# A change to a kernel

A Trainium2 kernel in raw Bass. Each change is traced through the code before it is run; then its result is given, and at the end why.

## The inputs

From the reference program:

~~~python
kernel_name = 'mk_vit_tower_cls_d1_tok_img768_r4_731d1c'
~~~

The reference program's inputs, by name, type and shape:

~~~text
x: float32 [32, 64, 64, 3]
cls_tok: float32 [1, 1, 192]
L0_tok_W0: float32 [192, 192]
L0_tok_b0: float32 [192]
L0_tok_W1: float32 [768, 192]
L0_tok_b1: float32 [192]
L0_tok_W2: float32 [3072, 192]
L0_tok_b2: float32 [192]
L0_attn_Wq: float32 [192, 512]
L0_attn_Wk: float32 [192, 512]
L0_attn_Wv: float32 [192, 768]
L0_attn_Wrk: float32 [32, 512]
L0_attn_r_w_bias: float32 [8, 64]
L0_attn_r_r_bias: float32 [8, 64]
L0_attn_Wo: float32 [768, 192]
L0_attn_bo: float32 [192]
L0_ffn_in_weight: float32 [768, 192]
L0_ffn_in_bias: float32 [768]
L0_ffn_out_weight: float32 [768, 192]
~~~

## The kernel

This version passes the check below. Parts that the changes do not touch are left out, as marked.

~~~python
from contextlib import ExitStack
import numpy as np
import concourse.bass as bass
from concourse import mybir
F32 = mybir.dt.float32
F32R = mybir.dt.float32r
ALU = mybir.AluOpType
ACT = mybir.ActivationFunctionType
AX = mybir.AxisListType
B, IMG, CH = 32, 64, 3
D = 192
H, KD, VD, RF = 8, 64, 96, 32
OC = H * VD // 128
HID = 768
PATCHES = (8, 16, 32)
GRIDS = tuple(IMG // p for p in PATCHES)
FIRST_TOKEN = (1, 1 + GRIDS[0] ** 2, 1 + GRIDS[0] ** 2 + GRIDS[1] ** 2)
T = FIRST_TOKEN[2] + GRIDS[2] ** 2
EPS = 1e-5
QSCALE = KD ** -0.5
KC = 2
DK = D // KC
G = 4
NQ = B // G
NT = G * T
TILE = 114
TILES = [(j * TILE, min(TILE, NT - j * TILE)) for j in range(-(-NT // TILE))]
HH = H // 2
HALVES = 2 * G
HT = HH * T
J = 4
RG = -(-T // J)
RWIN = 2 * T - 1
OQ = OC // 2 * 4
RBATCH = 4
RBATCHES = -(-RG // RBATCH)
HB = H * G
QM = H * KD // 128
MH = HID // 128
PIX = PATCHES[0] ** 2 * CH
SUB = (PATCHES[2] // PATCHES[0]) ** 2
NB = B * GRIDS[2] ** 2
FINE = GRIDS[0] ** 2
TOK_TILES = ([("fine", i) for i in range(8, 16)] + [("mid", t) for t in range(4)] + [("large", 0)]
             + [("fine", i) for i in range(8)])
TOK_SIZE = {"fine": 0, "mid": 1, "large": 2}
LATE = 5 * G
FIRST_MID, LARGE = TOK_TILES.index(("mid", 0)), TOK_TILES.index(("large", 0))
KA, KB = 128, D - 128
WQ, WK, WV, WIN = 0, H * KD, 2 * H * KD, 2 * H * KD + H * VD
WCOLS = WIN + HID
RING = 4
PRE_ORDER = ([("xt", k) for k in range(KC)] + [("qk", m) for m in range(4)] + [("qk", 4), ("u", 0), ("qk", 5), ("u", 1)]
             + [("rel", r) for r in range(RBATCHES)] + [("qk", m) for m in range(6, 2 * QM)]
             + [("v", n) for n in range(2 * G)])
PRE_N = {use: n for n, use in enumerate(PRE_ORDER)}
PRE_USES = len(PRE_ORDER)
POST_WO, POST_XT, POST_UP, POST_DOWN = 0, 3, 5, 5 + MH
POST_USES = POST_DOWN + 3
LAG_SUMS, LAG_PROBS, LAG_VALUES = 1, 2, 3
GELU_SLOT = 6
PLAN = {
    (0, 0): [("v", 0), ("norm1", 0)],
    (0, 1): [("v", 1)],
    (0, 2): [("norm1", 1)],
    (1, 0): [("v", 2)],
    (1, 1): [("v", 3), ("xt", 0)],
    (2, 0): [("qk", 0), ("qk", 1)],
    (2, 1): [("qk", 2), ("qk", 3)],
    (2, 2): [("qk", 4), ("u", 0)],
    (3, 0): [("qk", 5), ("u", 1)],
    (3, 1): [("wo", 0)],
    (4, 0): [("wo", 1)],
    (4, 1): [("rel", 0), ("rel", 1)],
    (4, 2): [("wo", 2), ("norm2", 0)],
    (5, 0): [("rel", 2), ("rel", 3), ("norm2", 1)],
    (5, 1): [("rel", 4), ("rel", 5), ("bias", 0)],
    (5, 2): [("x2t", 0)],
    (6, 0): [("qk", 6)],
    (6, 1): [("up", 0), ("up", 1)],
    (6, 2): [("up", 2), ("up", 3)],
    (7, 0): [("up", 4), ("up", 5), ("qk", 7)],
    (7, 1): [("down", 0), ("down", 1)],
    (7, 2): [("down", 2)],
}
TAIL_WO = {0: 0, 2: 1}
OF_POST = ("wo", "norm2", "x2t", "up", "down")
assert PRE_N["qk", QM - 1] % 2 == PRE_N["u", 0] % 2 == PRE_N["u", 1] % 2 != PRE_N["rel", 0] % 2
assert PRE_USES % 2 == 0 and POST_USES % 2 == 0
def positional_windows():
    nb = RF // 2
    rate = np.exp(np.log(T + 1) / nb).astype(np.float32)
    widths = rate ** np.arange(1, nb + 1, dtype=np.float32) - np.float32(1)
    pos = np.arange(RWIN)[None, :] - np.arange(J)[:, None] - (T - 1)
    inside = (widths[None, :, None] > np.abs(pos)[:, None, :]).astype(np.float32)
    signed = np.sign(pos)[:, None, :] * inside
    return np.concatenate([inside, signed], axis=1).reshape(J * RF, RWIN).astype(np.float32)
def build(nc, ins, out):
    with ExitStack() as ctx:
        def sb(name, shape, dtype=F32):
            return ctx.enter_context(nc.sbuf_tensor(name, shape, dtype))
        def psum(name):
            return ctx.enter_context(nc.psum_tensor(name, [128, 512], F32))
        def sem(name):
            return ctx.enter_context(nc.semaphore(name))
# ... lines 106 to 119 left out
        windows = sb("windows", [J * RF, RWIN])
# ... lines 121 to 126 left out
        v_sb = arena_v[:, :].rearrange("p (r i h v) -> p r i h v", r=2, i=G, h=H)
        w_tok2 = arena_v[0:DK, 0:KC * SUB * D].rearrange("p (k s d) -> p k s d", k=KC, s=SUB)
        arena_r = sb("arena_r", [128, 2 * HB * T])
        rel_sb = arena_r[:, :].rearrange("p (r n t) -> p r n t", r=2, n=HB)
        pix = arena_r[0:DK, 0:KC * SUB * NB].rearrange("p (k s n) -> p k s n", k=KC, s=SUB)
        k_sb = sb("k_sb", [128, 2, QM, NT])
        arena_k = k_sb[:, :, :, :].rearrange("p r m n -> p (r m n)")
        w_tok0 = arena_k[0:DK, 0:KC * D].rearrange("p (k d) -> p k d", k=KC)
        w_tok1 = arena_k[0:DK, KC * D:5 * KC * D].rearrange("p (k s d) -> p k s d", k=KC, s=4)
        arena_p = sb("arena_p", [128, max(3 * RING * HT, len(TOK_TILES) * D)])
        tok_sb = arena_p[:, 0:len(TOK_TILES) * D].rearrange("p (r d) -> p r d", r=len(TOK_TILES))
        hid = sb("hid", [128, MH, NT])
        pix_rest = hid[0:DK, :, :].rearrange("p m n -> p (m n)")[:, 0:KC * (B - LATE) * FINE].rearrange(
            "p (k n) -> p k n", k=KC)
        h_in = sb("h_in", [128, 2, 3, D])
        h_bo = sb("h_bo", [128, 2, 3, D])
        ln1_stats = sb("ln1_stats", [128, 3, 6])
        ln1_mv = sb("ln1_mv", [128, 3, 2])
        ln1_rstd = sb("ln1_rstd", [128, 3])
        xn = sb("xn", [128, 3, D])
        x_hi = sb("x_hi", [128, NT], F32R)
        x_lo = sb("x_lo", [128, NT], F32R)
        x_b = sb("x_b", [128, NT], F32R)
        q_sb = sb("q_sb", [128, 2, QM, NT])
        u_diag = sb("u_diag", [J * RF, J, H, G, RG])
        pix_late = u_diag[0:DK].rearrange("p j h i g -> p (j h i g)")[:, 0:KC * LATE * FINE].rearrange(
            "p (k n) -> p k n", k=KC)
        st_sb = sb("st_sb", [T, 2, HH, T])
        smax = sb("smax", [T, 2, HH])
        shifted = sb("shifted", [T, 2, HH, T])
        prob, probn, pt_sb = (arena_p[0:T, i * RING * HT:(i + 1) * RING * HT].rearrange(
            "p (r h t) -> p r h t", r=RING, h=HH) for i in range(3))
        psums = sb("psums", [T, RING, HH])
        precip = sb("precip", [T, RING, HH])
        arena_o = sb("arena_o", [128, WCOLS])
        ot_sb = arena_o[:, 0:OC * NT].rearrange("p (c n) -> p c n", c=OC)
        w_a_raw = arena_o[:, 0:WCOLS]
        w_b_raw = q_sb[:, :, :, :].rearrange("p r m n -> p (r m n)")[:, 0:WCOLS]
        h1 = sb("h1", [128, 3, D])
        ln2_stats = sb("ln2_stats", [128, 3, 6])
        ln2_mv = sb("ln2_mv", [128, 3, 2])
# ... lines 168 to 174 left out
        pt_ps, ot_ps = psum("pt_ps"), psum("ot_ps")
        pre_ps = [psum("pre_ps0"), psum("pre_ps1")]
        post_ps = [psum("post_ps0"), psum("post_ps1")]
        tok_ps = [pre_ps[0], pre_ps[1], post_ps[0], post_ps[1], s_ps[0], ot_ps]
        h_dram = nc.dram_tensor("h_scratch", (B, T, D), F32, kind="Internal").ap()
        h_rows = h_dram.rearrange("b t d -> (b t) d")
# ... lines 181 to 202 left out
        pre_full = [sem("pre_full0"), sem("pre_full1")]
        pre_evac = [sem("pre_evac0"), sem("pre_evac1")]
# ... lines 205 to 219 left out
        def wait(eng, s, value):
            if isinstance(value, int) and value <= 0:
                return
            eng.wait_ge(s, value)
        def pre_count(q, n):
            return q * (PRE_USES // 2) + (n // 2 + 1)
        def post_count(q, n):
            return q * (POST_USES // 2) + (n // 2 + 1)
        def lagged(q, par, slot, lag):
            if slot >= lag:
                return None if isinstance(q, int) and q == NQ else (q, par, slot - lag, q * HALVES + (slot - lag))
            if isinstance(q, int) and q == 0:
                return None
            k = slot - lag + HALVES
            return (q - 1, 1 - par, k, q * HALVES + (slot - lag))
        def image(where):
            q, _, k, _ = where
            return q * G + k // 2, k % 2
        def ring(where):
            return where[2] % RING
        def dense(work, q, par, slot, part, pre, post):
            for kind, n in PLAN.get((slot, part), ()):
                if kind not in work:
                    continue
                if kind == "v":
                    work[kind](q, par, n)
                elif kind in OF_POST and post:
                    work[kind](q - 1, 1 - par, n)
                elif kind not in OF_POST and pre:
                    work[kind](q + 1, 1 - par, n)
        def rel_copies(par, r):
            bank = pre_ps[PRE_N["rel", r] % 2]
            first = r * RBATCH
            whole = min(RBATCH, T // J - first)
            pairs = [(rel_sb[0:T, par, :, J * first:J * (first + whole)].rearrange("p n (g j) -> p n g j", j=J),
                      bank[0:T, 0:whole * J * HB].rearrange("p (g j n) -> p n g j", g=whole, j=J))]
            if first + whole < min(first + RBATCH, RG):
                js = T - J * (first + whole)
                pairs.append((rel_sb[0:T, par, :, J * (first + whole):T],
                              bank[0:T, whole * J * HB:(whole * J + js) * HB].rearrange("p (j n) -> p n j", j=js)))
            return pairs
        def passes(eng, iteration, tail):
            iteration(0, 0, pre=True, post=False)
            with eng.Fori(1, NQ - 1, 2) as q:
                iteration(q, 1, pre=True, post=True)
                iteration(q + 1, 0, pre=True, post=True)
            iteration(NQ - 1, 1, pre=False, post=True)
            tail(NQ, 0)
        @block.sync
        def _(sp):
            def load_weights(name, c0, c1):
                sp.dma_start(w_a_raw[:, c0:c1], ins["w_a"][:, c0:c1]).then_inc(ld[name], 16)
                sp.dma_start(w_b_raw[:, c0:c1], ins["w_b"][:, c0:c1]).then_inc(ld[name], 16)
            sp.dma_start(w_tok0, ins["w0"]).then_inc(ld["w0"], 16)
            sp.dma_start(pix_rest, ins["pix_fine"][:, :, LATE * FINE:]).then_inc(ld["fine"], 16)
            sp.dma_start(b_tok[:, :, :], ins["b_tok"]).then_inc(ld["btok"], 16)
            sp.dma_start(pix_late, ins["pix_fine"][:, :, 0:LATE * FINE]).then_inc(ld["late"], 16)
            sp.dma_start(w_tok1, ins["w1"]).then_inc(ld["w1"], 16)
            for k in range(KC):
                sp.dma_start(pix[:, k], ins["pix"][:, k]).then_inc(ld["pix"], 16)
            for k in range(KC):
                sp.dma_start(w_tok2[:, k], ins["w2"][:, k]).then_inc(ld["w2"], 16)
            sp.dma_start(w_rkt[:, :, :], ins["w_rkt"]).then_inc(ld["u"], 16)
            sp.dma_start(rr_bias[:, :], ins["rr_bias"]).then_inc(ld["u"], 16)
            sp.dma_start(rw_bias[:, :], ins["rw_bias"]).then_inc(ld["rwb"], 16)
            sp.dma_start(ident[:, :], ins["ident"]).then_inc(ld["const"], 16)
            sp.dma_start(windows[:, :], ins["windows"]).then_inc(ld["const"], 16)
            sp.dma_start(b_o[:, :], ins["b_o"]).then_inc(ld["const"], 16)
            load_weights("qk", WQ, WV)
# ... lines 289 to 293 left out
            def load_quad(q, par):
                wait(sp, ln1_step, (q - 1) * 9)
                wait(sp, hbo_done, q - 1)
                for j, (t0, rows) in enumerate(TILES):
                    sp.dma_start(h_in[0:rows, par, j, :],
                                 h_rows[bass.ds(q * NT + t0, rows), :]).then_inc(h_ld[par], 16)
            def store_quad(q):
                for j, (t0, rows) in enumerate(TILES):
                    sp.wait_ge(post_evac[(POST_DOWN + j) % 2], post_count(q, POST_DOWN + j))
                    sp.dma_start(out_rows[bass.ds(q * NT + t0, rows), :],
                                 y_sb[0:rows, j, :]).then_inc(y_out, 16)
# ... lines 305 to 323 left out
        def _(pool):
# ... lines 325 to 331 left out
            def split(name, c0, c1, step):
                pool.wait_ge(ld[name], 32)
                nc.gpsimd.tensor_copy(w_hi[:, c0:c1], w_a_raw[:, c0:c1]).then_inc(w_split, 1)
                nc.gpsimd.tensor_copy(w_bhi[:, c0:c1], w_b_raw[:, c0:c1]).then_inc(w_split, 1)
                pool.wait_ge(w_split, step + 1)
                nc.gpsimd.tensor_tensor(w_lo[:, c0:c1], w_a_raw[:, c0:c1], w_hi[:, c0:c1].bitcast(F32),
                                        ALU.subtract).then_inc(w_split, 1)
                pool.wait_ge(w_split, step + 2)
                nc.gpsimd.tensor_tensor(w_blo[:, c0:c1], w_b_raw[:, c0:c1], w_bhi[:, c0:c1].bitcast(F32),
                                        ALU.subtract).then_inc(w_split, 1)
            def bias(q, par, _):
                pool.wait_ge(h_ld[par], (q - par) * 24 + 48)
                wait(pool, post_evac[0], post_count(q - 2, POST_WO + 2))
                wait(pool, post_evac[1], post_count(q - 2, POST_WO + 1))
                nc.gpsimd.tensor_tensor(h_bo[:, par], h_in[:, par],
                                        b_o[:, :].unsqueeze(1).to_broadcast([128, 3, D]),
                                        ALU.add).then_inc(hbo_done, 1)
            def rstd(q, step, rstd_step, mv, out):
                pool.wait_ge(step, q * 9 + 6)
                nc.gpsimd.tensor_tensor(out[:, :], mv[:, :, 1], eps[:, :], ALU.add).then_inc(rstd_step, 1)
                pool.wait_ge(rstd_step, 2 * q + 1)
                nc.gpsimd.tensor_tensor(out[:, :], out[:, :], neg_half[:, :], ALU.pow).then_inc(rstd_step, 1)
            def normalize(where):
                if where is None:
                    return
                a, buf = where[3], ring(where)
                pool.wait_ge(recip_done, a + 1)
                wait(pool, pt_full, a - RING + 1)
                nc.gpsimd.tensor_tensor(probn[:, buf], prob[:, buf],
                                        precip[:, buf].unsqueeze(2).to_broadcast([T, HH, T]),
                                        ALU.mult).then_inc(probn_done, 1)
# ... lines 363 to 367 left out
            def iteration(q, par, pre, post):
                for slot in range(HALVES):
                    dense(work, q, par, slot, 0, pre, post)
                    dense(work, q, par, slot, 1, pre, post)
                    normalize(lagged(q, par, slot, LAG_SUMS))
                    dense(work, q, par, slot, 2, pre, post)
            def tail(q, par):
                for slot in range(LAG_SUMS):
                    normalize(lagged(q, par, slot, LAG_SUMS))
                work["norm2"](q - 1, 1 - par, 0)
# ... lines 378 to 380 left out
            pool.wait_ge(tok_mm, len(TOK_TILES))
            nc.gpsimd.memset(u_diag[:, :, :, :, :], 0.0).then_inc(cleared, 1)
            pool.wait_ge(ld["const"], 48)
            bias(0, 0, 0)
# ... lines 385 to 387 left out
        def _(pe):
            def bias_products():
                pe.wait_ge(ld["u"], 32)
                pe.wait_ge(diff_done, 1)
                for j in range(J):
                    for h in range(H):
                        p = KD * (h % 2)
                        bank = (s_ps[1], pt_ps)[h % 2]
                        last = nc.tensor.matmul(bank[j * RF:(j + 1) * RF, h // 2:h // 2 + 1],
                                                w_rkt[p:p + KD, h // 2, :], r_diff[p:p + KD, h // 2:h // 2 + 1],
                                                start=True, stop=True)
                last.then_inc(u_mm, 1)
            for i, (kind, t) in enumerate(TOK_TILES):
# ... lines 401 to 424 left out
                last.then_inc(tok_mm, 1)
            def pre_use(q, n):
                wait(pe, pre_evac[n % 2], q * (PRE_USES // 2) + n // 2)
                return pre_ps[n % 2]
            def xt(q, par, _):
                pe.wait_ge(ln1_step, (q + 1) * 9)
                banks = [pre_use(q, PRE_N["xt", k]) for k in range(KC)]
                for k, (row, rows) in enumerate(((0, KA), (KA, KB))):
                    bank = banks[k]
                    for j, (t0, tokens) in enumerate(TILES):
                        last = nc.tensor.transpose(bank[0:rows, t0:t0 + tokens], xn[0:tokens, j, row:row + rows],
                                                   ident[0:tokens, 0:tokens])
                    last.then_inc(pre_full[PRE_N["xt", k] % 2], 1)
            def qk(q, par, m):
                n = PRE_N["qk", m]
                c = WQ + m * 128
                bank = pre_use(q, n)
                if m == 0:
                    for k in range(KC):
                        pe.wait_ge(pre_evac[PRE_N["xt", k] % 2], pre_count(q, PRE_N["xt", k]))
                passes_of = [(w_hi, x_hi), (w_hi, x_lo), (w_lo, x_hi), (w_bhi, x_b), (w_blo, x_b)]
                for i, (w, x) in enumerate(passes_of):
                    last = nc.tensor.matmul(bank[:, 0:NT], w[:, c:c + 128], x[:, :], start=(i == 0),
                                            stop=(i == len(passes_of) - 1))
                last.then_inc(pre_full[n % 2], 1)
            def v(q, par, img):
                tok = slice(img * T, (img + 1) * T)
                passes_of = [(x_hi, w_hi), (x_hi, w_lo), (x_lo, w_hi), (x_b, w_bhi), (x_b, w_blo)]
                for half in range(2):
                    n = PRE_N["v", 2 * img + half]
                    bank = pre_use(q, n)
                    c = WV + half * HH * VD
                    for i, (x, w) in enumerate(passes_of):
                        last = nc.tensor.matmul(bank[0:T, 0:HH * VD], x[:, tok], w[:, c:c + HH * VD],
                                                start=(i == 0), stop=(i == len(passes_of) - 1))
                    last.then_inc(pre_full[n % 2], 1)
            def u(q, par, half):
                n = PRE_N["u", half]
                bank = pre_use(q, n)
                m = QM - 2
                pe.wait_ge(pre_evac[PRE_N["qk", m] % 2], pre_count(q, PRE_N["qk", m]))
                nc.tensor.ldweights(zeros_bf[:, :], tile_position=(0, 0))
                p = KD * half
                for hh in range(HH):
                    for j in range(J):
                        count = len(range(j, T, J))
                        o = bank[j * RF:(j + 1) * RF, hh * G * RG:(hh + 1) * G * RG]
                        o = o.rearrange("p (i g) -> p i g", i=G)[:, :, 0:count]
                        qj = q_sb[p:p + KD, par, hh, :].rearrange("p (i t) -> p i t", i=G)[:, :, j::J]
                        last = nc.tensor.matmul(o, w_rkt[p:p + KD, hh, :], qj, start=True, stop=True)
                last.then_inc(pre_full[n % 2], 1)
            def rel(q, par, r):
                n = PRE_N["rel", r]
                bank = pre_use(q, n)
                if r == 0:
                    pe.wait_ge(pre_evac[PRE_N["u", 1] % 2], pre_count(q, PRE_N["u", 1]))
                for g in range(r * RBATCH, min((r + 1) * RBATCH, RG)):
                    js = min(J, T - g * J)
                    c = (g - r * RBATCH) * J * HB
                    last = nc.tensor.matmul(bank[0:T, c:c + js * HB], windows[:, T - 1 - J * g:2 * T - 1 - J * g],
                                            u_diag[:, 0:js, :, :, g].rearrange("p j h i -> p j (h i)"),
                                            start=True, stop=True)
                last.then_inc(pre_full[n % 2], 1)
            def content(where):
                if where is None or where[2] % 2:
                    return
                q, par, k, _ = where
                img, n = k // 2, image(where)[0]
                if k == 0:
                    for m in (2 * QM - 2, 2 * QM - 1):
                        pe.wait_ge(pre_evac[PRE_N["qk", m] % 2], pre_count(q, PRE_N["qk", m]))
                for half in range(2):
                    wait(pe, s_evac[half], n)
                tok = slice(img * T, (img + 1) * T)
                for hh in range(HH):
                    for half in range(2):
                        p = KD * half
                        last = nc.tensor.matmul(s_ps[half][0:T, hh * T:(hh + 1) * T], k_sb[p:p + KD, par, hh, tok],
                                                q_sb[p:p + KD, par, hh, tok], start=True, stop=True)
                        if hh == HH - 1:
                            last.then_inc(st_full[half], 1)
            def scores_transpose(where):
                if where is None:
                    return
                n, half = image(where)
                pe.wait_ge(st_evac[half], n + 1)
                for hh in range(HH):
                    last = nc.tensor.transpose(s_ps[half][0:T, hh * T:(hh + 1) * T], st_sb[:, half, hh, :],
                                               ident[0:T, 0:T])
                last.then_inc(s_full[half], 1)
            def probs_transpose(where):
                if where is None:
                    return
                a, buf = where[3], ring(where)
                pe.wait_ge(probn_done, a + 1)
                wait(pe, pt_evac, a)
                for hh in range(HH):
                    last = nc.tensor.transpose(pt_ps[0:T, hh * T:(hh + 1) * T], probn[:, buf, hh, :], ident[0:T, 0:T])
                last.then_inc(pt_full, 1)
            def weighted_values(where):
# ... lines 525 to 528 left out
                if half == 0:
                    for n in (PRE_N["v", 2 * img], PRE_N["v", 2 * img + 1]):
                        pe.wait_ge(pre_evac[n % 2], pre_count(q, n))
                pe.wait_ge(pt_evac, a + 1)
                wait(pe, ot_evac, a)
# ... lines 534 to 540 left out
            def post_use(q, n):
                wait(pe, post_evac[n % 2], q * (POST_USES // 2) + n // 2)
                return post_ps[n % 2]
            def wo(q, par, j):
                t0, rows = TILES[j]
                n = POST_WO + j
                bank = post_use(q, n)
                halves = 2 * (-(-(t0 + rows) // T))
                pe.wait_ge(ot_evac, q * HALVES + halves)
                for c in range(OC):
                    last = nc.tensor.matmul(bank[0:rows, 0:D], ot_sb[:, c, t0:t0 + rows], w_o[:, c, :],
                                            start=(c == 0), stop=(c == OC - 1))
                last.then_inc(post_full[n % 2], 1)
            def x2t(q, par, _):
                pe.wait_ge(ln2_step, (q + 1) * 9)
                banks = [post_use(q, POST_XT + k) for k in range(KC)]
                for k, (row, rows) in enumerate(((0, KA), (KA, KB))):
                    n = POST_XT + k
                    bank = banks[k]
                    for j, (t0, tokens) in enumerate(TILES):
                        last = nc.tensor.transpose(bank[0:rows, t0:t0 + tokens], x2[0:tokens, j, row:row + rows],
                                                   ident[0:tokens, 0:tokens])
                    last.then_inc(post_full[n % 2], 1)
# ... lines 564 to 576 left out
            def down(q, par, j):
# ... lines 578 to 586 left out
                last.then_inc(post_full[n % 2], 1)
            work = {"xt": xt, "qk": qk, "v": v, "u": u, "rel": rel, "wo": wo, "x2t": x2t, "up": up, "down": down}
            def iteration(q, par, pre, post):
                for slot in range(HALVES):
                    content(lagged(q, par, slot, 0))
                    dense(work, q, par, slot, 0, pre, post)
                    scores_transpose(lagged(q, par, slot, 0))
                    dense(work, q, par, slot, 1, pre, post)
                    probs_transpose(lagged(q, par, slot, LAG_PROBS))
                    dense(work, q, par, slot, 2, pre, post)
                    weighted_values(lagged(q, par, slot, LAG_VALUES))
            def tail(q, par):
                for slot in range(LAG_VALUES):
                    if slot < LAG_PROBS:
                        probs_transpose(lagged(q, par, slot, LAG_PROBS))
                    if slot in TAIL_WO:
                        wo(q - 1, 1 - par, TAIL_WO[slot])
                    weighted_values(lagged(q, par, slot, LAG_VALUES))
                wo(q - 1, 1 - par, 2)
                x2t(q - 1, 1 - par, 0)
                for m in range(MH):
                    up(q - 1, 1 - par, m)
                for j in range(3):
                    down(q - 1, 1 - par, j)
            pe.wait_ge(ld["const"], 48)
            pe.wait_ge(cleared, 2)
            xt(0, 0, 0)
            pe.wait_ge(w_split, 4)
            pe.wait_ge(u_ready, 1)
            for kind, n in PRE_ORDER[KC:]:
                if kind != "v":
                    work[kind](0, 0, n)
            pe.wait_ge(w_split, 8)
            for name, count in (("o", 16), ("out", 16)):
                pe.wait_ge(ld[name], count)
            passes(pe, iteration, tail)
        @block.scalar
        def _(act):
            def xt(q, par, _):
                for k, (rows, dst) in enumerate(((KA, x_hi), (KB, x_b))):
                    n = PRE_N["xt", k]
                    act.wait_ge(pre_full[n % 2], pre_count(q, n))
                    nc.scalar.copy(dst[0:rows, :], pre_ps[n % 2][0:rows, 0:NT]).then_inc(x_hi_done, 1)
            def qk(q, par, m):
                if m >= QM:
                    return
                n = PRE_N["qk", m]
                act.wait_ge(pre_full[n % 2], pre_count(q, n))
                nc.scalar.activation(q_sb[:, par, m, :], pre_ps[n % 2][:, 0:NT], ACT.Identity,
                                     bias=rw_bias[:, m:m + 1], scale=QSCALE).then_inc(pre_evac[n % 2], 1)
            def v(q, par, img):
                for half in range(2):
                    n = PRE_N["v", 2 * img + half]
                    act.wait_ge(pre_full[n % 2], pre_count(q, n))
                    nc.scalar.copy(v_sb[0:T, par, img, half * HH:(half + 1) * HH, :],
                                   pre_ps[n % 2][0:T, 0:HH * VD]).then_inc(pre_evac[n % 2], 1)
            def rel(q, par, r):
                if r % 2:
                    return
                n = PRE_N["rel", r]
                act.wait_ge(pre_full[n % 2], pre_count(q, n))
                for o, i in rel_copies(par, r):
                    last = nc.scalar.copy(o, i)
                last.then_inc(pre_evac[n % 2], 1)
            def exponentials(where):
                if where is None:
                    return
                a, (n, half) = where[3], image(where)
                act.wait_ge(s_evac[half], n + 1)
                wait(act, probn_done, a - RING + 1)
                nc.scalar.activation(prob[:, ring(where)], shifted[:, half],
                                     ACT.Exp).then_inc(exp_done, 1)
            def probs_copy(where):
                if where is None:
                    return
                a, buf = where[3], ring(where)
                act.wait_ge(pt_full, a + 1)
                wait(act, ot_full, a - RING + 1)
                nc.scalar.copy(pt_sb[:, buf], pt_ps[0:T, 0:HT]).then_inc(pt_evac, 1)
            def outputs_copy(where):
                if where is None:
                    return
                _, _, k, a = where
                img, half = divmod(k, 2)
                act.wait_ge(ot_full, a + 1)
                c = OC // 2
                nc.scalar.copy(ot_sb[:, half * c:(half + 1) * c, img * T:(img + 1) * T],
                               ot_ps[:, 0:c * T].rearrange("p (c t) -> p c t", c=c)).then_inc(ot_evac, 1)
            def x2t(q, par, _):
                for k, (rows, dst) in enumerate(((KA, x2_hi), (KB, x2_b))):
                    n = POST_XT + k
                    act.wait_ge(post_full[n % 2], post_count(q, n))
                    nc.scalar.copy(dst[0:rows, :], post_ps[n % 2][0:rows, 0:NT]).then_inc(x2_hi_done, 1)
            def up(q, par, m):
                n = POST_UP + m
                act.wait_ge(post_full[n % 2], post_count(q, n))
                nc.scalar.activation(hid[:, m, :], post_ps[n % 2][:, 0:NT], ACT.Gelu,
                                     bias=b_in[:, m:m + 1]).then_inc(post_evac[n % 2], 1)
            work = {"xt": xt, "qk": qk, "v": v, "rel": rel, "x2t": x2t, "up": up}
            def iteration(q, par, pre, post):
                for slot in range(HALVES):
                    dense(work, q, par, slot, 0, pre, post)
                    dense(work, q, par, slot, 1, pre, post)
                    if slot == GELU_SLOT + 1:
                        exponentials(lagged(q, par, slot - 1, 0))
                    if slot != GELU_SLOT:
                        exponentials(lagged(q, par, slot, 0))
                    probs_copy(lagged(q, par, slot, LAG_PROBS))
                    dense(work, q, par, slot, 2, pre, post)
                    outputs_copy(lagged(q, par, slot, LAG_VALUES))
            def tail(q, par):
                for slot in range(LAG_VALUES):
                    if slot < LAG_PROBS:
                        probs_copy(lagged(q, par, slot, LAG_PROBS))
                    outputs_copy(lagged(q, par, slot, LAG_VALUES))
                x2t(q - 1, 1 - par, 0)
                for m in range(MH):
                    up(q - 1, 1 - par, m)
            for i, (kind, t) in enumerate(TOK_TILES):
                act.wait_ge(tok_add, i + 1)
                size = TOK_SIZE[kind]
                rows = h_dram[:, FIRST_TOKEN[size]:FIRST_TOKEN[size] + GRIDS[size] ** 2, :]
                if kind == "fine":
                    act.dma_start(rows[2 * t:2 * t + 2], tok_sb[:, i, :]).then_inc(
                        first_wr if 2 * t < G else fine_wr, 16)
                elif kind == "mid":
                    rows = rows.rearrange("b (Y y X x) d -> y x Y X b d", Y=2, X=2, y=2)[t // 2, t % 2]
                    for Y in range(2):
                        act.dma_start(rows[Y], tok_sb[64 * Y:64 * Y + 64, i, :]).then_inc(coarse_wr, 16)
                else:
                    act.dma_start(rows.rearrange("b n d -> n b d"), tok_sb[:, i, :]).then_inc(coarse_wr, 16)
            xt(0, 0, 0)
            act.wait_ge(ld["rwb"], 16)
            for kind, n in PRE_ORDER[KC:]:
                if kind in ("qk", "rel"):
                    work[kind](0, 0, n)
            act.wait_ge(ld["bin"], 16)
            act.wait_ge(coarse_wr, 9 * 16)
            act.wait_ge(first_wr, 2 * 16)
            act.wait_ge(fine_wr, 14 * 16)
            passes(act, iteration, tail)
        @block.vector
        def _(dve):
            dve.wait_ge(ld["btok"], 16)
            def add_bias(i):
                dve.wait_ge(tok_mm, i + 1)
                kind = TOK_TILES[i][0]
                nc.vector.tensor_tensor(tok_sb[:, i, :], tok_ps[i % len(tok_ps)][:, 0:D],
                                        b_tok[:, TOK_SIZE[kind], :], ALU.add).then_inc(tok_add, 1)
            def aggregate(q, step, stats, mv):
                dve.wait_ge(step, q * 9 + 3)
                nc.vector.memset(spare[:, :], 0.0)
                for j, (_, rows) in enumerate(TILES):
                    nc.vector.bn_aggr(mv[0:rows, j, :], stats[0:rows, j, :]).then_inc(step, 1)
            def normalize(q, step, rstd_step, src, mv, rstd, dst):
                dve.wait_ge(rstd_step, 2 * (q + 1))
                for j, (_, rows) in enumerate(TILES):
                    nc.vector.tensor_scalar(dst[0:rows, j, :], src[0:rows, j, :], mv[0:rows, j, 0:1],
                                            rstd[0:rows, j:j + 1], ALU.subtract, ALU.mult).then_inc(step, 1)
            def norm1(q, par, part):
                if part == 0:
                    dve.wait_ge(h_ld[par], (q - par) * 24 + 48)
                    for j, (_, rows) in enumerate(TILES):
                        nc.vector.bn_stats(ln1_stats[0:rows, j, :], h_in[0:rows, par, j, :]).then_inc(ln1_step, 1)
                    aggregate(q, ln1_step, ln1_stats, ln1_mv)
                else:
                    normalize(q, ln1_step, ln1_rstd_step, h_in[:, par], ln1_mv, ln1_rstd, xn)
            def xt(q, par, _):
                for k, (src, dst) in enumerate(((x_hi, x_lo[:, :]), (x_b, x_b[KB:2 * KB, :]))):
                    n = PRE_N["xt", k]
                    rows = (KA, KB)[k]
                    dve.wait_ge(x_hi_done, 2 * q + (k + 1))
                    nc.vector.tensor_tensor(dst, pre_ps[n % 2][0:rows, 0:NT], src[0:rows, :].bitcast(F32),
                                            ALU.subtract).then_inc(pre_evac[n % 2], 1)
            def qk(q, par, m):
                if m < QM:
                    return
                n = PRE_N["qk", m]
                dve.wait_ge(pre_full[n % 2], pre_count(q, n))
                nc.vector.tensor_copy(k_sb[:, par, m - QM, :], pre_ps[n % 2][:, 0:NT]).then_inc(pre_evac[n % 2], 1)
            def u(q, par, half):
                n = PRE_N["u", half]
                dve.wait_ge(pre_full[n % 2], pre_count(q, n))
                for j in range(J):
                    count = len(range(j, T, J))
                    rows = slice(j * RF, (j + 1) * RF)
                    heads = slice(half, H, 2)
                    ps = pre_ps[n % 2][rows, 0:HH * G * RG].rearrange("p (h i g) -> p h i g", h=HH, i=G)
                    by_head = u_bias[rows, heads].unsqueeze(2).unsqueeze(3).to_broadcast([RF, HH, G, count])
                    last = nc.vector.tensor_tensor(u_diag[rows, j, heads, :, 0:count], ps[:, :, :, 0:count],
                                                   by_head, ALU.add)
                last.then_inc(pre_evac[n % 2], 1)
            def rel(q, par, r):
                if r % 2 == 0:
                    return
                n = PRE_N["rel", r]
                dve.wait_ge(pre_full[n % 2], pre_count(q, n))
                for o, i in rel_copies(par, r):
                    last = nc.vector.tensor_copy(o, i)
                last.then_inc(pre_evac[n % 2], 1)
            def scores_add(where):
                if where is None or where[2] % 2:
                    return
                q, par, k, _ = where
                img, n = k // 2, image(where)[0]
                if k == 0:
                    for r in (RBATCHES - 2, RBATCHES - 1):
                        dve.wait_ge(pre_evac[PRE_N["rel", r] % 2], pre_count(q, PRE_N["rel", r]))
                for half in range(2):
                    dve.wait_ge(st_full[half], n + 1)
                    rel = rel_sb[0:T, par].rearrange("p (h i) t -> p h i t", i=G)[:, half::2, img, :]
                    nc.vector.tensor_tensor(st_sb[:, half], s_ps[half][0:T, 0:HT].rearrange("p (h t) -> p h t", h=HH),
                                            rel, ALU.add).then_inc(st_evac[half], 1)
            def scores_shift(where):
                if where is None:
                    return
                a, (n, half) = where[3], image(where)
                ps = s_ps[half][0:T, 0:HT].rearrange("p (h t) -> p h t", h=HH)
                dve.wait_ge(s_full[half], n + 1)
                nc.vector.reduce_max(smax[:, half], ps, AX.X).then_inc(max_done, 1)
                dve.wait_ge(max_done, a + 1)
                nc.vector.tensor_tensor(shifted[:, half], ps, smax[:, half].unsqueeze(2).to_broadcast([T, HH, T]),
                                        ALU.subtract).then_inc(s_evac[half], 1)
            def prob_sums(where):
                if where is None:
                    return
                a, buf = where[3], ring(where)
                dve.wait_ge(exp_done, a + 1)
                nc.vector.reduce_sum(psums[:, buf], prob[:, buf], AX.X).then_inc(sum_done, 1)
                dve.wait_ge(sum_done, a + 1)
                nc.vector.reciprocal(precip[:, buf], psums[:, buf]).then_inc(recip_done, 1)
            def wo(q, par, j):
                rows = TILES[j][1]
                n = POST_WO + j
                if j == 0:
                    dve.wait_ge(hbo_done, q + 1)
                dve.wait_ge(post_full[n % 2], post_count(q, n))
                nc.vector.tensor_tensor(h1[0:rows, j, :], post_ps[n % 2][0:rows, 0:D], h_bo[0:rows, par, j, :],
                                        ALU.add).then_inc(post_evac[n % 2], 1)
                dve.wait_ge(post_evac[n % 2], post_count(q, n))
                nc.vector.bn_stats(ln2_stats[0:rows, j, :], h1[0:rows, j, :]).then_inc(ln2_step, 1)
            def norm2(q, par, part):
                if part == 0:
                    aggregate(q, ln2_step, ln2_stats, ln2_mv)
                else:
                    normalize(q, ln2_step, ln2_rstd_step, h1, ln2_mv, ln2_rstd, x2)
            def x2t(q, par, _):
                for k, (src, dst) in enumerate(((x2_hi, x2_lo[:, :]), (x2_b, x2_b[KB:2 * KB, :]))):
                    n = POST_XT + k
                    rows = (KA, KB)[k]
                    dve.wait_ge(x2_hi_done, 2 * q + (k + 1))
                    nc.vector.tensor_tensor(dst, post_ps[n % 2][0:rows, 0:NT], src[0:rows, :].bitcast(F32),
                                            ALU.subtract).then_inc(post_evac[n % 2], 1)
            def down(q, par, j):
                rows = TILES[j][1]
                n = POST_DOWN + j
                if j == 0:
                    wait(dve, y_out, q * 48)
                dve.wait_ge(post_full[n % 2], post_count(q, n))
                nc.vector.tensor_tensor(y_sb[0:rows, j, :], post_ps[n % 2][0:rows, 0:D], h1[0:rows, j, :],
                                        ALU.add).then_inc(post_evac[n % 2], 1)
            work = {"norm1": norm1, "xt": xt, "qk": qk, "u": u, "rel": rel, "wo": wo, "norm2": norm2,
                    "x2t": x2t, "down": down}
            def iteration(q, par, pre, post):
                for slot in range(HALVES):
                    scores_add(lagged(q, par, slot, 0))
                    dense(work, q, par, slot, 0, pre, post)
                    scores_shift(lagged(q, par, slot, 0))
                    dense(work, q, par, slot, 1, pre, post)
                    prob_sums(lagged(q, par, slot, LAG_SUMS))
                    dense(work, q, par, slot, 2, pre, post)
            def tail(q, par):
                for slot in range(LAG_SUMS):
                    prob_sums(lagged(q, par, slot, LAG_SUMS))
                for j in range(3):
                    wo(q - 1, 1 - par, j)
                norm2(q - 1, 1 - par, 0)
                norm2(q - 1, 1 - par, 1)
                x2t(q - 1, 1 - par, 0)
                for j in range(3):
                    down(q - 1, 1 - par, j)
            for i in range(len(TOK_TILES)):
                if i == FIRST_MID:
                    dve.wait_ge(ld["u"], 32)
                    dve.wait_ge(ld["rwb"], 16)
                    nc.vector.tensor_tensor(r_diff[:, :], rr_bias[:, :], rw_bias[:, :],
                                            ALU.subtract).then_inc(diff_done, 1)
                if i == LARGE + 1:
                    dve.wait_ge(u_mm, 1)
                    for half, bank in enumerate((s_ps[1], pt_ps)):
                        last = nc.vector.tensor_copy(u_bias[:, half::2], bank[:, 0:HH])
                    last.then_inc(u_ready, 1)
                add_bias(i)
            dve.wait_ge(cleared, 1)
            norm1(0, 0, 0)
            norm1(0, 0, 1)
            xt(0, 0, 0)
            dve.wait_ge(cleared, 3)
            for kind, n in PRE_ORDER[KC:]:
                if kind != "v":
                    work[kind](0, 0, n)
            passes(dve, iteration, tail)
def kernel(x, cls_tok, L0_tok_W0, L0_tok_b0, L0_tok_W1, L0_tok_b1, L0_tok_W2, L0_tok_b2, L0_attn_Wq, L0_attn_Wk,
           L0_attn_Wv, L0_attn_Wrk, L0_attn_r_w_bias, L0_attn_r_r_bias, L0_attn_Wo, L0_attn_bo, L0_ffn_in_weight,
           L0_ffn_in_bias, L0_ffn_out_weight):
    import concourse.bacc as bacc
    from concourse.bass_utils import run_bass_kernel_spmd
    a = np.asarray
    p = PATCHES[0]
    def chunked(w):
        return a(w).reshape(KC, DK, -1).transpose(1, 0, 2)
    def patch_weight(w, side):
        w = a(w).reshape(side, p, side, p, CH, D).transpose(1, 3, 4, 0, 2, 5)
        return w.reshape(KC, DK, side * side, D).transpose(1, 0, 2, 3)
    pix = a(x).reshape(B, 2, 4, p, 2, 4, p, CH).transpose(3, 6, 7, 2, 5, 1, 4, 0)
    pix_fine = a(x).reshape(B, GRIDS[0], p, GRIDS[0], p, CH).transpose(2, 4, 5, 0, 1, 3)
    wide = np.concatenate([a(L0_attn_Wq), a(L0_attn_Wk), a(L0_attn_Wv), a(L0_ffn_in_weight).T], axis=1)
    b_tok = np.stack([a(L0_tok_b0), a(L0_tok_b1), a(L0_tok_b2)])
    arrays = {
        "pix": pix.reshape(KC, DK, SUB, NB).transpose(1, 0, 2, 3),
        "pix_fine": pix_fine.reshape(KC, DK, B * FINE).transpose(1, 0, 2),
        "cls": np.broadcast_to(a(cls_tok)[0], (B, D)),
        "w0": chunked(L0_tok_W0),
        "w1": patch_weight(L0_tok_W1, 2),
        "w2": patch_weight(L0_tok_W2, 4),
        "b_tok": np.broadcast_to(b_tok[None], (128, 3, D)),
        "w_a": wide[0:KA],
        "w_b": np.concatenate([wide[KA:D], wide[KA:D]]),
        "w_rkt": a(L0_attn_Wrk).reshape(RF, HH, 2, KD).transpose(2, 3, 1, 0).reshape(128, HH, RF),
        "rw_bias": a(L0_attn_r_w_bias).reshape(QM, 128).T,
        "rr_bias": a(L0_attn_r_r_bias).reshape(QM, 128).T,
        "w_o": a(L0_attn_Wo).reshape(HH, 2, VD, D).transpose(1, 0, 2, 3).reshape(OC, 128, D).transpose(1, 0, 2),
        "b_o": np.broadcast_to(a(L0_attn_bo)[None], (128, D)),
        "b_in": a(L0_ffn_in_bias).reshape(MH, 128).T,
        "w_out": a(L0_ffn_out_weight).reshape(MH, 128, D).transpose(1, 0, 2),
        "ident": np.eye(128, dtype=np.float32),
        "windows": positional_windows(),
    }
    nc = bacc.Bacc("TRN2", target_bir_lowering=False, num_devices=1)
    feeds, ins = {}, {}
    for name, value in arrays.items():
        value = np.ascontiguousarray(value)
        feeds[f"in_{name}"] = value
        ins[name] = nc.dram_tensor(f"in_{name}", value.shape, mybir.dt.from_np(value.dtype), kind="ExternalInput").ap()
    out = nc.dram_tensor("out_h", (B, T, D), F32, kind="ExternalOutput").ap()
    build(nc, ins, out)
    result = run_bass_kernel_spmd(nc, [feeds], core_ids=[0])
    return result.results[0]["out_h"]
~~~

## The check

Each version is built for the chip and then run in the instruction-level simulator with its race detector on. The run must end, and the outputs must be finite and agree with the reference within bounds. A version can fail by a data race, a semaphore race, a deadlock, NaN or inf, wrong values, a read of memory that it has not written, or a refusal by the build. The simulator fills memory that was never written with NaN and refuses most reads of bytes that still belong to an earlier tile.

## Change 1, to the kernel above

~~~diff
--- before.py
+++ after.py
@@ -29,12 +29,13 @@
 HALVES = 2 * G
 HT = HH * T
 J = 4
+JP = 2
 RG = -(-T // J)
 RWIN = 2 * T - 1
 OQ = OC // 2 * 4
-RBATCH = 4
+HB = H * G
+RBATCH = 512 // (JP * HB)
 RBATCHES = -(-RG // RBATCH)
-HB = H * G
 QM = H * KD // 128
 MH = HID // 128
 PIX = PATCHES[0] ** 2 * CH
@@ -51,10 +52,12 @@
 WCOLS = WIN + HID
 RING = 4
 PRE_ORDER = ([("xt", k) for k in range(KC)] + [("qk", m) for m in range(4)] + [("qk", 4), ("u", 0), ("qk", 5), ("u", 1)]
-             + [("rel", r) for r in range(RBATCHES)] + [("qk", m) for m in range(6, 2 * QM)]
+             + [("rel", r) for r in range(2 * RBATCHES)] + [("qk", m) for m in range(6, 2 * QM)]
              + [("v", n) for n in range(2 * G)])
 PRE_N = {use: n for n, use in enumerate(PRE_ORDER)}
 PRE_USES = len(PRE_ORDER)
+FIRST_PRE = ([("qk", m) for m in range(5)] + [("u", 0), ("qk", 5), ("u", 1)]
+             + [("rel", r) for r in range(RBATCHES)] + [("qk", 6), ("qk", 7)])
 POST_WO, POST_XT, POST_UP, POST_DOWN = 0, 3, 5, 5 + MH
 POST_USES = POST_DOWN + 3
 LAG_SUMS, LAG_PROBS, LAG_VALUES = 1, 2, 3
@@ -71,10 +74,10 @@
     (3, 0): [("qk", 5), ("u", 1)],
     (3, 1): [("wo", 0)],
     (4, 0): [("wo", 1)],
-    (4, 1): [("rel", 0), ("rel", 1)],
+    (4, 1): [("rel", 0)],
     (4, 2): [("wo", 2), ("norm2", 0)],
-    (5, 0): [("rel", 2), ("rel", 3), ("norm2", 1)],
-    (5, 1): [("rel", 4), ("rel", 5), ("bias", 0)],
+    (5, 0): [("rel", 1), ("norm2", 1)],
+    (5, 1): [("rel", 2), ("bias", 0)],
     (5, 2): [("x2t", 0)],
     (6, 0): [("qk", 6)],
     (6, 1): [("up", 0), ("up", 1)],
@@ -148,8 +151,9 @@
         x_lo = sb("x_lo", [128, NT], F32R)
         x_b = sb("x_b", [128, NT], F32R)
         q_sb = sb("q_sb", [128, 2, QM, NT])
-        u_diag = sb("u_diag", [J * RF, J, H, G, RG])
-        pix_late = u_diag[0:DK].rearrange("p j h i g -> p (j h i g)")[:, 0:KC * LATE * FINE].rearrange(
+        arena_u = sb("arena_u", [J * RF, max(JP * H * G * RG, KC * LATE * FINE)])
+        u_diag = arena_u[:, 0:JP * H * G * RG].rearrange("p (j h i g) -> p j h i g", j=JP, h=H, i=G)
+        pix_late = arena_u[0:DK, 0:KC * LATE * FINE].rearrange(
             "p (k n) -> p k n", k=KC)
         st_sb = sb("st_sb", [T, 2, HH, T])
         smax = sb("smax", [T, 2, HH])
@@ -247,16 +251,16 @@
                     work[kind](q - 1, 1 - par, n)
                 elif kind not in OF_POST and pre:
                     work[kind](q + 1, 1 - par, n)
-        def rel_copies(par, r):
-            bank = pre_ps[PRE_N["rel", r] % 2]
-            first = r * RBATCH
-            whole = min(RBATCH, T // J - first)
-            pairs = [(rel_sb[0:T, par, :, J * first:J * (first + whole)].rearrange("p n (g j) -> p n g j", j=J),
-                      bank[0:T, 0:whole * J * HB].rearrange("p (g j n) -> p n g j", g=whole, j=J))]
-            if first + whole < min(first + RBATCH, RG):
-                js = T - J * (first + whole)
-                pairs.append((rel_sb[0:T, par, :, J * (first + whole):T],
-                              bank[0:T, whole * J * HB:(whole * J + js) * HB].rearrange("p (j n) -> p n j", j=js)))
+        def rel_copies(par, r, pair):
+            bank = pre_ps[PRE_N["rel", 2 * r + pair] % 2]
+            first, j0 = r * RBATCH, JP * pair
+            whole = min(RBATCH, (T - JP - j0) // J + 1 - first)
+            tokens = rel_sb[0:T, par, :, J * first:J * (first + whole)].rearrange("p n (g j) -> p n g j", j=J)
+            pairs = [(tokens[:, :, :, j0:j0 + JP],
+                      bank[0:T, 0:whole * JP * HB].rearrange("p (g j n) -> p n g j", g=whole, j=JP))]
+            t = J * (first + whole) + j0
+            if first + whole < min(first + RBATCH, RG) and t < T:
+                pairs.append((rel_sb[0:T, par, :, t], bank[0:T, whole * JP * HB:whole * JP * HB + HB]))
             return pairs
         def passes(eng, iteration, tail):
             iteration(0, 0, pre=True, post=False)
@@ -474,17 +478,23 @@
                         last = nc.tensor.matmul(o, w_rkt[p:p + KD, hh, :], qj, start=True, stop=True)
                 last.then_inc(pre_full[n % 2], 1)
             def rel(q, par, r):
-                n = PRE_N["rel", r]
-                bank = pre_use(q, n)
                 if r == 0:
                     pe.wait_ge(pre_evac[PRE_N["u", 1] % 2], pre_count(q, PRE_N["u", 1]))
+                banks = [pre_use(q, PRE_N["rel", 2 * r + pair]) for pair in range(2)]
+                last = {}
                 for g in range(r * RBATCH, min((r + 1) * RBATCH, RG)):
-                    js = min(J, T - g * J)
-                    c = (g - r * RBATCH) * J * HB
-                    last = nc.tensor.matmul(bank[0:T, c:c + js * HB], windows[:, T - 1 - J * g:2 * T - 1 - J * g],
-                                            u_diag[:, 0:js, :, :, g].rearrange("p j h i -> p j (h i)"),
-                                            start=True, stop=True)
-                last.then_inc(pre_full[n % 2], 1)
+                    for pair, bank in enumerate(banks):
+                        tokens = min(JP, T - g * J - JP * pair)
+                        if tokens <= 0:
+                            continue
+                        rows = slice(JP * RF * pair, JP * RF * (pair + 1))
+                        c = (g - r * RBATCH) * JP * HB
+                        last[pair] = nc.tensor.matmul(bank[0:T, c:c + tokens * HB],
+                                                      windows[rows, T - 1 - J * g:2 * T - 1 - J * g],
+                                                      u_diag[rows, 0:tokens, :, :, g].rearrange("p j h i -> p j (h i)"),
+                                                      start=True, stop=True)
+                for pair in range(2):
+                    last[pair].then_inc(pre_full[PRE_N["rel", 2 * r + pair] % 2], 1)
             def content(where):
                 if where is None or where[2] % 2:
                     return
@@ -613,9 +623,8 @@
             xt(0, 0, 0)
             pe.wait_ge(w_split, 4)
             pe.wait_ge(u_ready, 1)
-            for kind, n in PRE_ORDER[KC:]:
-                if kind != "v":
-                    work[kind](0, 0, n)
+            for kind, n in FIRST_PRE:
+                work[kind](0, 0, n)
             pe.wait_ge(w_split, 8)
             for name, count in (("o", 16), ("out", 16)):
                 pe.wait_ge(ld[name], count)
@@ -641,11 +650,9 @@
                     nc.scalar.copy(v_sb[0:T, par, img, half * HH:(half + 1) * HH, :],
                                    pre_ps[n % 2][0:T, 0:HH * VD]).then_inc(pre_evac[n % 2], 1)
             def rel(q, par, r):
-                if r % 2:
-                    return
-                n = PRE_N["rel", r]
+                n = PRE_N["rel", 2 * r]
                 act.wait_ge(pre_full[n % 2], pre_count(q, n))
-                for o, i in rel_copies(par, r):
+                for o, i in rel_copies(par, r, 0):
                     last = nc.scalar.copy(o, i)
                 last.then_inc(pre_evac[n % 2], 1)
             def exponentials(where):
@@ -717,7 +724,7 @@
                     act.dma_start(rows.rearrange("b n d -> n b d"), tok_sb[:, i, :]).then_inc(coarse_wr, 16)
             xt(0, 0, 0)
             act.wait_ge(ld["rwb"], 16)
-            for kind, n in PRE_ORDER[KC:]:
+            for kind, n in FIRST_PRE:
                 if kind in ("qk", "rel"):
                     work[kind](0, 0, n)
             act.wait_ge(ld["bin"], 16)
@@ -773,15 +780,13 @@
                     heads = slice(half, H, 2)
                     ps = pre_ps[n % 2][rows, 0:HH * G * RG].rearrange("p (h i g) -> p h i g", h=HH, i=G)
                     by_head = u_bias[rows, heads].unsqueeze(2).unsqueeze(3).to_broadcast([RF, HH, G, count])
-                    last = nc.vector.tensor_tensor(u_diag[rows, j, heads, :, 0:count], ps[:, :, :, 0:count],
+                    last = nc.vector.tensor_tensor(u_diag[rows, j % JP, heads, :, 0:count], ps[:, :, :, 0:count],
                                                    by_head, ALU.add)
                 last.then_inc(pre_evac[n % 2], 1)
             def rel(q, par, r):
-                if r % 2 == 0:
-                    return
-                n = PRE_N["rel", r]
+                n = PRE_N["rel", 2 * r + 1]
                 dve.wait_ge(pre_full[n % 2], pre_count(q, n))
-                for o, i in rel_copies(par, r):
+                for o, i in rel_copies(par, r, 1):
                     last = nc.vector.tensor_copy(o, i)
                 last.then_inc(pre_evac[n % 2], 1)
             def scores_add(where):
@@ -790,8 +795,9 @@
                 q, par, k, _ = where
                 img, n = k // 2, image(where)[0]
                 if k == 0:
-                    for r in (RBATCHES - 2, RBATCHES - 1):
-                        dve.wait_ge(pre_evac[PRE_N["rel", r] % 2], pre_count(q, PRE_N["rel", r]))
+                    for pair in range(2):
+                        n = PRE_N["rel", 2 * RBATCHES - 2 + pair]
+                        dve.wait_ge(pre_evac[n % 2], pre_count(q, n))
                 for half in range(2):
                     dve.wait_ge(st_full[half], n + 1)
                     rel = rel_sb[0:T, par].rearrange("p (h i) t -> p h i t", i=G)[:, half::2, img, :]
@@ -882,9 +888,8 @@
             norm1(0, 0, 1)
             xt(0, 0, 0)
             dve.wait_ge(cleared, 3)
-            for kind, n in PRE_ORDER[KC:]:
-                if kind != "v":
-                    work[kind](0, 0, n)
+            for kind, n in FIRST_PRE:
+                work[kind](0, 0, n)
             passes(dve, iteration, tail)
 def kernel(x, cls_tok, L0_tok_W0, L0_tok_b0, L0_tok_W1, L0_tok_b1, L0_tok_W2, L0_tok_b2, L0_attn_Wq, L0_attn_Wk,
            L0_attn_Wv, L0_attn_Wrk, L0_attn_r_w_bias, L0_attn_r_r_bias, L0_attn_Wo, L0_attn_bo, L0_ffn_in_weight,
~~~

### Trace

1. The diff in order.
 - Constants: `JP = 2`. `RBATCH = 512 // (JP * HB)`. `HB` moves above it.
 - `PRE_ORDER` lists `2 * RBATCHES` rel uses. `FIRST_PRE` is new, and `PLAN` has three rel steps instead of six.
 - SBUF: `arena_u` replaces the `u_diag` tensor. `u_diag` and `pix_late` become views of it.
 - `rel_copies(par, r, pair)`: columns of `rel_sb` and of `pre_ps`.
 - PE `rel`: two banks, half the rows of `windows` and `u_diag`, two `pre_full` increments.
 - PE, ACT and DVE prologues walk `FIRST_PRE`.
 - ACT `rel` takes pair 0, DVE `rel` takes pair 1, and DVE `u` writes slot `j % JP`.
 - DVE `scores_add`: the wait on the final rel uses at k = 0 is rewritten.

2. Constants. `GRIDS` = (8, 4, 2), so T = 1 + 64 + 16 + 4 = 85 and NT = 340. `RG` = 22, `HB` = 32, `RBATCH` = 512 // 64 = 8, `RBATCHES` = 3. There are six rel uses, the number that six batches of four groups gave before. `PRE_ORDER` numbers: xt 0 and 1, qk 0 to 3 at 2 to 5, qk 4 at 6, u 0 at 7, qk 5 at 8, u 1 at 9, rel 0 to 5 at 10 to 15, qk 6 and 7 at 16 and 17, v at 18 to 25. `PRE_USES` = 26 is even. The parity assertion has 5, 7 and 9 odd against 10 even. Both assertions hold.

3. Arena. `u_diag` needs 2·8·4·22 = 1408 floats and `pix_late` needs 2·20·64 = 2560, so `arena_u` is 2560 floats, down from 2816. Does the clear still cover what rel reads? `memset(u_diag[:, :, :, :, :], 0.0)` covers all 128 partitions of the 1408 columns, after `tok_mm` has reached its total, so the pixel reads are done. DVE waits `cleared` before writing. Every byte rel can read is zeroed or written.

4. Block structure. DVE `u` writes partitions 32j to 32j+31 at slot `j % 2`. Pair 0 holds j = 0 in rows 0–31 slot 0 and j = 1 in rows 32–63 slot 1. Pair 1 holds j = 2 and 3 likewise in rows 64–127. The other block in each pair stays zero. A 64-row contraction with `windows[rows, ...]` therefore gives each token only its own j. Both operands start at partition 0 or 64, legal row positions in the Trainium skill's TensorE page. The sum is right.

5. Rel columns. r = 0: g = 0 writes 0:64 and g = 7 writes 448:512, filling one bank of 512 fp32. r = 1 is the same for g = 8 to 15. r = 2, g = 16 to 21: at g = 21, pair 0 has min(2, 85 − 84) = 1 token at c = 320, columns 320:352, and pair 1 has −1 and is skipped. `rel_copies` for r = 2: pair 0 has `whole` = min(8, 83 // 4 + 1 − 16) = 5, then t = 84 reads 320:352. Pair 1 has `whole` = min(8, 81 // 4 + 1 − 16) = 5, t = 86, no extra copy. Tokens 0 to 84 are each written once, and no unwritten PSUM column is read.

6. Row tiles and banks. Do two row tiles write one bank at once? Pair 0 goes to n = 10, 12, 14, which is `pre_ps[0]`, and pair 1 to 11, 13, 15, which is `pre_ps[1]`. The skill's PSUM page forbids different row tiles in the same bank; here the banks differ. Each bank is guarded by `pre_use` against its previous evacuation, and the earlier u matmuls in `pre_ps[1]` are evacuated before rel starts. Matmuls complete in program order, so an increment on each pair's last matmul covers that bank.

7. Evacuation. ACT waits `pre_full[0]` at `pre_count(q, 10 + 2r)` and increments `pre_evac[0]`; DVE does the same with n = 11 + 2r on `pre_evac[1]`. At q = 0, r = 0 both counts are 6. PE's `pre_use` for n = 10 waits 5 and for n = 11 waits 5, satisfied by qk 5 and u 1. At r = 2 both waits are 7, met by the r = 1 copies. All three engines walk `FIRST_PRE` in one order, so the prologue finishes with no cycle.

8. `scores_add`. The function begins `img, n = k // 2, image(where)[0]`. At q = 0, k = 0 this sets n = 0. The new block then runs `n = PRE_N["rel", 2 * RBATCHES - 2 + pair]` for pair 0 and 1, in the same function scope. Is n put back before its next use? The next lines are `for half in range(2):` and `dve.wait_ge(st_full[half], n + 1)`. Nothing restores it. After the loop n = 15, so the wait is for `st_full[0] >= 16` where image 0 needs 1. The removed loop used `r` and left n alone.

9. Can `st_full[0]` reach 16? PE `content` adds 1 to each half per image, on even slots. In slot 0 of the first iteration image 0 raises it to 1. PE then does v 0 and comes to `scores_transpose`, which waits `st_evac[0] >= 1`. Only DVE's `scores_add` raises `st_evac[0]`, in the instruction right behind the blocked wait. PE stops there, so image 1's `content` is never issued; that would also need `s_evac` from `scores_shift`, still later on DVE. `st_full[0]` stays at 1.

10. Other releases. ACT in slot 0 copies v and then reaches `exponentials`, which waits `s_evac[0] >= 1`, again from DVE. Pool can do its early items, but none of them increments `st_full`. No engine can free DVE.

11. Forecast. The layout, the batch arithmetic and the bank handling hold up. The reused name `n` makes the first score addition wait for 16 where only 1 can arrive, on every schedule. DVE waits on PE's `st_full` while PE waits on DVE's `st_evac`, so the run should stop in slot 0 of the first quad, before any output.

Verdict before the run: it deadlocks (chance of passing: 2 in 100).

### Result

The version deadlocked.

~~~text
DeadlockException: Deadlock detected!
simulate(): machine quiescent with 71 timeline(s) still parked — deadlock:
  core 0 I-102: parked on SemWait { wait: SyncWait { sync_type: semaphore, id: 132, ant_name: Some("ln1_step"), wait_mode: sem_ge_reg, wait_value: None, wait_reg: Some("SP_tmp_99") }, receive_overhead_ns: 0 }
  core 0 I-289: parked on SemWait { wait: SyncWait { sync_type: semaphore, id: 132, ant_name: Some("ln1_step"), wait_mode: sem_ge_imm, wait_value: Some(15), wait_reg: None }, receive_overhead_ns: 35 }
  core 0 I-3101: parked on SemWait { wait: SyncWait { sync_type: semaphore, id: 136, ant_name: Some("pre_full0"), wait_mode: sem_ge_imm, wait_value: Some(11), wait_reg: None }, receive_overhead_ns: 8 }
[cut]
~~~

## Trying a fix

Step 8 found it: `scores_add` overwrites the image number `n`. Steps 9 and 10 give the standstill. `pre_full0` at 11 is ACT's wait for v 1's n = 20, which PE never reaches; `ln1_step` at 15 is Pool's `rstd` for q = 1. DVE's wait is cut.

~~~diff
--- before.py
+++ after.py
@@ -797,6 +797,6 @@
                 if k == 0:
                     for pair in range(2):
-                        n = PRE_N["rel", 2 * RBATCHES - 2 + pair]
-                        dve.wait_ge(pre_evac[n % 2], pre_count(q, n))
+                        use = PRE_N["rel", 2 * RBATCHES - 2 + pair]
+                        dve.wait_ge(pre_evac[use % 2], pre_count(q, use))
                 for half in range(2):
                     dve.wait_ge(st_full[half], n + 1)
~~~

With its own name for the rel use, `n` stays the image number, so image 0 waits for `st_full` at 1, which `content` supplies. The rel waits stay at uses 14 and 15. No tensor or increment changes. What remains is a fault hidden behind the stop: the interleaved ACT and DVE writes to `rel_sb`, or the 64-row products. Their columns, parities and bank handovers check out on paper, so a pass is likely. Chance of passing: 91 in 100.

The patched version passed the check.

The pass confirms that the clobbered `n` was the fault and that nothing behind the stop fails the check; the patched version was not run on a chip. The patch cures the fault: image 0's addition again waits for 1, and both rel waits remain. It adds no order and gives up no part of the change. Its single hunk was tested by itself.

## Why change 1 failed

The rule, from how the code is built: Python evaluates a semaphore threshold when it emits the wait, so a name rebound before that line changes the emitted value. Before the change the loop variable was `r`, and `n` kept the image number down to `dve.wait_ge(st_full[half], n + 1)`. A chip would hang as well, by the code, since these semaphore waits are in the program (not run).

The trace in hindsight. The forecast of a deadlock was right.

Step 10 is false where it says "ACT in slot 0 copies v and then reaches `exponentials`". `PLAN` puts `("v", 1)` at (0, 1), ahead of `exponentials`, and PE issues it only after `scores_transpose`. ACT therefore stops at `pre_full[0]` for use 20. The conclusion of that step stands: no engine can free DVE.

Steps 8 and 9, which decide the case, hold. The patched version's pass in the simulator bears out the layout and bank handling of steps 3 to 7 there. No deciding step rested on left-out lines.

To carry over. When a change to a Python-built kernel assigns a name, as this one assigns `n`, check whether a later line of the same function still needs the name's earlier value, here for a semaphore threshold, and recompute what that line emits.
